# A change to a kernel

A Trainium2 kernel in Tile. Each change is traced through the code before it is run; then its result is given, and at the end why.

## The inputs

From the reference program:

~~~python
kernel_name = 'mk_perceiver_d4_seqx_r4_ac1f24'
~~~

The reference program's inputs, by name, type and shape:

~~~text
x: float32 [16, 64, 256]
ctx_768: float32 [16, 1024, 192]
mask_BxS2_bk0: bool [16, 1024]
L0_xattn_Wq: float32 [256, 256]
L0_xattn_Wk: float32 [256, 192]
L0_xattn_Wv: float32 [256, 192]
L0_xattn_Wo: float32 [256, 256]
L0_attn_ln_w: float32 [256]
L0_attn_ln_b: float32 [256]
L0_attn_in_proj_w: float32 [1288, 256]
L0_attn_conv_w: float32 [768, 4]
L0_attn_conv_b: float32 [768]
L0_attn_dt_bias: float32 [8]
L0_attn_A_log: float32 [8]
L0_attn_D: float32 [8]
L0_attn_norm_w: float32 [512]
L0_attn_out_proj_w: float32 [256, 512]
L0_ffn_gate_w: float32 [8, 256]
L0_ffn_up_w: float32 [8, 256, 256]
L0_ffn_up_b: float32 [8, 256]
L0_ffn_down_w: float32 [8, 256, 256]
L0_ffn_down_b: float32 [8, 256]
L0_ffn_sh_up_w: float32 [256, 256]
L0_ffn_sh_up_b: float32 [256]
L0_ffn_sh_down_w: float32 [256, 256]
L0_ffn_sh_down_b: float32 [256]
L1_xattn_Wq: float32 [256, 512]
L1_xattn_Wk: float32 [192, 512]
L1_xattn_Wv: float32 [192, 512]
L1_xattn_Wo: float32 [512, 256]
L1_xattn_bo: float32 [256]
L1_attn_norm_w: float32 [256]
L1_attn_in_proj_w: float32 [1024, 256]
L1_attn_in_proj_b: float32 [1024]
L1_attn_conv_w: float32 [512, 512, 4]
L1_attn_conv_b: float32 [512]
L1_attn_out_proj_w: float32 [256, 512]
L1_attn_out_proj_b: float32 [256]
L1_attn_A_log: float32 [512, 16]
L1_attn_D_param: float32 [512]
L1_attn_dt: float32 [512]
L1_attn_B_param: float32 [512, 16]
L1_attn_C_param: float32 [512, 16]
L1_ffn_gate_w: float32 [8, 256]
L1_ffn_w1: float32 [8, 256, 1024]
L1_ffn_b1: float32 [8, 1024]
L1_ffn_w2: float32 [8, 1024, 256]
L1_ffn_b2: float32 [8, 256]
L2_xattn_Wq: float32 [256, 512]
L2_xattn_Wk: float32 [192, 512]
L2_xattn_Wv: float32 [192, 512]
L2_xattn_Wo: float32 [512, 256]
L2_xattn_bo: float32 [256]
L2_attn_in_proj_w: float32 [1024, 256]
L2_attn_conv_w: float32 [512, 1, 4]
L2_attn_conv_b: float32 [512]
L2_attn_x_proj_w: float32 [48, 512]
L2_attn_dt_proj_w: float32 [512, 16]
L2_attn_dt_proj_b: float32 [512]
L2_attn_A_log: float32 [512, 16]
L2_attn_D: float32 [512]
L2_attn_norm_w: float32 [512]
L2_attn_out_proj_w: float32 [256, 512]
L2_ffn_gate_w: float32 [8, 256]
L2_ffn_correction_bias: float32 [8]
L2_ffn_Wg: float32 [8, 256, 128]
L2_ffn_Wu: float32 [8, 256, 128]
L2_ffn_Wd: float32 [8, 128, 256]
L2_ffn_Wg_s: float32 [256, 128]
L2_ffn_Wu_s: float32 [256, 128]
L2_ffn_Wd_s: float32 [128, 256]
L3_xattn_ln_x_g: float32 [192]
L3_xattn_ln_x_b: float32 [192]
L3_xattn_ln_l_g: float32 [256]
L3_xattn_ln_l_b: float32 [256]
L3_xattn_qn_g: float32 [64]
L3_xattn_kn_g: float32 [64]
L3_xattn_Wq: float32 [256, 256]
L3_xattn_Wkv: float32 [512, 192]
L3_xattn_Wlkv: float32 [512, 256]
L3_xattn_Wo: float32 [256, 256]
L3_xattn_bo: float32 [256]
L3_attn_Wq: float32 [256, 256]
L3_attn_Wk: float32 [256, 256]
L3_attn_Wv: float32 [256, 256]
L3_attn_Wo: float32 [256, 256]
L3_ffn_wg: float32 [256, 8]
L3_ffn_w1: float32 [8, 256, 1024]
L3_ffn_b1: float32 [8, 1024]
L3_ffn_w2: float32 [8, 1024, 256]
L3_ffn_b2: float32 [8, 256]
~~~

## The kernel

This version passes the check below. Parts that the changes do not touch are left out, as marked.

~~~python
from contextlib import ExitStack
import concourse.bass as bass
import concourse.tile as tile
from concourse import bass_utils, mybir
from concourse._compat import with_exitstack
from concourse.masks import make_identity
F32 = mybir.dt.float32
U8 = mybir.dt.uint8
AF = mybir.ActivationFunctionType
ALU = mybir.AluOpType
AX = mybir.AxisListType
PSUM = bass.MemoryType.PSUM
P = 128
B, TQ, D = 16, 64, 256
N = B * TQ
NT = N // P
S, C = 1024, 192
C1 = C - P
NKC = S // P
# ... lines 20 to 34 left out
    ("L3_xattn_ln_x_g", 2), ("L3_xattn_ln_x_b", 2), ("L3_xattn_ln_l_g", 2), ("L3_xattn_ln_l_b", 2),
    ("L3_xattn_qn_g", 1), ("L3_xattn_kn_g", 1),
    ("L3_ffn_b1", 64),
)
ROWS = Table(
    ("L0_ffn_sh_down_b", D), ("L1_xattn_bo", D), ("L1_attn_out_proj_b", D), ("L2_xattn_bo", D), ("L3_xattn_bo", D)
)
BCS = Table(("L0_attn_dt_bias", 8), ("L0_attn_A_log", 8), ("L0_attn_D", 8), ("L2_ffn_correction_bias", 8))
def bc(ap, axis, n):
    ap = ap.unsqueeze(axis)
    shape = list(ap.shape)
    shape[axis] = n
    return ap.to_broadcast(shape)
# ... lines 48 to 53 stand in the diff
        self.wpool = ctx.enter_context(tc.tile_pool(name="w", bufs=5))
        self.small = ctx.enter_context(tc.tile_pool(name="small", bufs=2))
        self.ident = self.const.tile([P, P], F32, name="ident")
        make_identity(nc, self.ident)
        self.ones = self.const.tile([P, P], F32, name="ones")
        nc.vector.memset(self.ones, 1.0)
        self.mhalf = self.const.tile([P, 64], F32, name="mhalf")
        nc.vector.memset(self.mhalf, -0.5)
        self.pcol = self.const.tile([P, COLS.n], F32, name="pcol")
        nc.scalar.dma_start(out=self.pcol, in_=a["pcol"])
        self.prow = self.const.tile([1, ROWS.n], F32, name="prow")
        nc.scalar.dma_start(out=self.prow, in_=a["prow"])
# ... lines 66 to 70 left out
        self.X = self.resid.tile([P, NT, D], F32, name="X")
        self.xn = self.resid.tile([P, NT, D], F32, name="xn")
        self.xnT = self.resid.tile([P, 2, N], F32, name="xnT")
    def make_masks(self):
        nc, const = self.nc, self.const
        self.leq = const.tile([P, P], F32, name="leq")
        nc.gpsimd.affine_select(
            out=self.leq, in_=self.ones, pattern=[[1, P]], compare_op=ALU.is_ge, fill=0.0, base=0, channel_multiplier=-1
        )
        self.gts = const.tile([P, P], F32, name="gts")
        nc.gpsimd.affine_select(
            out=self.gts, in_=self.ones, pattern=[[-1, P]], compare_op=ALU.is_gt, fill=0.0, base=0, channel_multiplier=1
# ... lines 83 to 87 left out
        nc.gpsimd.affine_select(
            out=self.lt8,
            in_=self.ones[:, 0:64].rearrange("p (e j) -> p e j", j=8),
# ... lines 91 to 97 left out
        lo, hi = COLS.at[name]
        return self.pcol[:p, lo + i : lo + i + n]
    def cols(self, name):
        lo, hi = COLS.at[name]
        return self.pcol[:, lo:hi]
    def row(self, name):
        lo, hi = ROWS.at[name]
        return self.prow[:, lo:hi]
    def bcast(self, name):
        lo, hi = BCS.at[name]
        return self.pbc[:, lo:hi]
    def w(self, src, shape, name):
# ... lines 110 to 117 stand in the diff
        else:
            self.nc.scalar.copy(out, in_)
    def rsqrt(self, out, in_, scale, eps, n):
        nc = self.nc
        t = self.small.tile([P, 64], F32, tag="rs", name="rs")
        p = out.shape[0]
        nc.gpsimd.tensor_scalar(t[:p, :n], in_, scale, eps, ALU.mult, ALU.add)
        nc.gpsimd.tensor_tensor(out, t[:p, :n], self.mhalf[:p, :n], ALU.pow)
    def layernorm(self, dst, src, eps=1e-5):
        nc = self.nc
        st = self.small.tile([P, NT, 6], F32, tag="st", name="st")
        mv = self.small.tile([P, NT, 2], F32, tag="mv", name="mv")
# ... lines 130 to 138 left out
    def to_T(self, dst, src, pool, tag, w=None, b=None):
        for g in range(2):
            for c in range(2):
                ps = pool.tile([P, 512], F32, tag=tag, name="psT")
                for k in range(4):
                    self.nc.tensor.transpose(
                        ps[:, k * P : (k + 1) * P], src[:, 4 * g + k, c * P : (c + 1) * P], self.ident
                    )
                out = dst[:, c, g * 512 : (g + 1) * 512]
                if w is None:
                    self.copy(c, out, ps)
                elif b is None:
# ... lines 151 to 153 left out
    def xattn_pools(self, es, L):
        tc = self.tc
        return (
            es.enter_context(tc.tile_pool(name=f"{L}one", bufs=1)),
            es.enter_context(tc.tile_pool(name=f"{L}two", bufs=2)),
            es.enter_context(tc.tile_pool(name=f"{L}thr", bufs=3)),
            es.enter_context(tc.tile_pool(name=f"{L}ps_s", bufs=2, space=PSUM)),
            es.enter_context(tc.tile_pool(name=f"{L}ps_t", bufs=2, space=PSUM)),
            es.enter_context(tc.tile_pool(name=f"{L}ps_o", bufs=1, space=PSUM)),
        )
    def load_ctxT(self, pool, b):
        cT = pool.tile([P, S + 512], F32, tag="cT", name="cT")
        self.nc.sync.dma_start(out=cT, in_=self.a["ctxT"][b])
        return cT[:, :S], cT[:, S:]
    def scores_exp(self, ps, pr, sm):
        nc = self.nc
        nm = self.small.tile([P, 1], F32, tag="nm", name="nm", bufs=4)
        nc.vector.tensor_reduce(nm, ps, AX.X, ALU.max, negate=True)
        nc.scalar.activation(pr, ps, AF.Exp, bias=nm, accum_out=sm)
    def transpose_keys(self, dst, pr, pool):
        for jh in range(2):
# ... lines 175 to 181 stand in the diff
        H = 16
        wq = self.w(a[f"{L}_Wq"].rearrange("(k p) n -> p k n", p=P), [P, 2, D], "wq")
        wk = self.w(a[f"{L}_Wk"].rearrange("(k p) n -> p k n", p=P), [P, 2, D], "wk")
        wv = self.w(a[f"{L}_Wv"].rearrange("(k p) n -> p k n", p=P), [P, 2, D], "wv")
        wo = self.w(a[f"{L}_Wo"].rearrange("(k p) n -> p k n", p=P), [P, 4, D], "wo")
        with ExitStack() as es:
            one, two, thr, ps_s, ps_t, ps_o = self.xattn_pools(es, L)
            own = one.tile([P, 2], F32, name="own")
            nc.vector.tensor_reduce(
                own, self.ident.rearrange("p (g h d) -> p h g d", h=2, d=16), AX.XY, ALU.add
            )
            nc.vector.tensor_scalar(own, own, 0.25, None, ALU.mult)
            eye2 = one.tile([P, TQ], F32, name="eye2")
            nc.gpsimd.tensor_tensor(eye2, self.ident[:, :TQ], self.ident[:, TQ:], ALU.add)
            spread = one.tile([P, 2, P], F32, name="spread")
            nc.gpsimd.memset(spread, 0.0)
            for e in range(2):
                for h in range(2):
                    c0 = 32 * (2 * e + h)
                    nc.gpsimd.memset(spread[64 * h : 64 * h + 64, e, c0 : c0 + 32], 1.0)
            vs = []
            for i in range(2):
                v = one.tile([P, NKC, H, 32], F32, name=f"v{i}")
                nc.gpsimd.memset(v, 0.0)
                vs.append(v)
            self.layernorm(self.xn, self.X)
            self.to_T(self.xnT, self.xn, ps_t, "t")
            qb = one.tile([P, 2, B, 2, TQ], F32, name="qb")
            for g in range(2):
                for m in range(2):
                    ps = ps_s.tile([P, 1024], F32, tag="s", name="psq")
                    for k in range(2):
                        self.mm(
                            ps[:, :512],
                            wq[:, k, m * P : (m + 1) * P],
                            self.xnT[:, k, g * 512 : (g + 1) * 512],
# ... lines 218 to 221 left out
                    bs = slice(g * 8, g * 8 + 8)
                    nc.vector.tensor_scalar(qb[:, m, bs, 0, :], src, own[:, 0:1], None, ALU.mult)
                    nc.scalar.mul(qb[:, m, bs, 1, :], src, own[:, 1:2])
            oT = None
            for b in range(B):
                c0, c1 = self.load_ctxT(two, b)
                kT = two.tile([P, 2, S], F32, tag="kT", name="kT")
                for m in range(2):
                    ps = ps_s.tile([P, S], F32, tag="s", name="psk")
                    ms = slice(m * P, (m + 1) * P)
                    for n in range(2):
                        cols = slice(n * 512, (n + 1) * 512)
                        self.mm(ps[:, cols], wk[:, 0, ms], c0[:, cols], True, False)
                    for n in range(2):
                        cols, rows = slice(n * 512, (n + 1) * 512), slice(n * 64, (n + 1) * 64)
                        self.mm(ps[:, cols], wk[rows, 1, ms], c1[rows, :], False, True)
                    nc.scalar.copy(kT[:, m, :], ps)
                v = vs[b % 2]
                for jh in range(2):
                    ps = ps_s.tile([P, 2, 2, D], F32, tag="s", name="psv")
                    for n in range(2):
                        for i in range(2):
                            j = 4 * n + 2 * jh + i
                            self.mm(ps[:, n, i], c0[:, j * P : (j + 1) * P], wv[:, 0, :], i == 0, False)
                    for i in range(2):
                        for n in range(2):
                            rows = slice(n * 64, (n + 1) * 64)
                            jj = 2 * jh + i
                            self.mm(
                                ps[:, n, i], c1[rows, jj * P : (jj + 1) * P], wv[rows, 1, :], False, i == 1
# ... lines 252 to 257 left out
                sums = two.tile([P, 2, 4], F32, tag="sums", name="sums")
                o = ps_o.tile([P, 4, TQ], F32, tag="o", name="o")
                for c in range(4):
                    pT = thr.tile([P, NKC, 2, P], F32, tag="pT", name="pT")
                    pss = [ps_s.tile([P, S], F32, tag="s", name="pss") for _ in range(2)]
                    m = c // 2
                    for n in range(2):
                        cols = slice(n * 512, (n + 1) * 512)
                        for e in range(2):
                            r = ((2 * c + e) % 4) * 32
                            ql = qb[r : r + 32, m, b].rearrange("p h q -> p (h q)")
                            self.mm(pss[e][:, cols], ql, kT[r : r + 32, m, cols])
                    for e in range(2):
                        pr = thr.tile([P, S], F32, tag="pr", name="pr")
                        self.scores_exp(pss[e], pr, sums[:, e, c : c + 1])
                        self.transpose_keys(pT[:, :, e, :], pr, ps_t)
                    for j in range(NKC):
                        for h in range(4):
                            self.mm(
                                o[32 * h : 32 * h + 32, c, :],
                                v[:, j, 4 * c + h, :],
                                pT[:, j, h // 2, (h % 2) * TQ : (h % 2 + 1) * TQ],
                                j == 0,
                                j == NKC - 1,
                            )
                ri = two.tile([P, 2, 4], F32, tag="ri", name="ri")
                nc.vector.reciprocal(ri, sums)
                rd = two.tile([P, 2, 4, TQ], F32, tag="rd", name="rd")
                nc.gpsimd.tensor_tensor(
                    rd.rearrange("p e c q -> p (e c) q"),
                    bc(eye2, 1, 8),
                    bc(ri.rearrange("p e c -> p (e c)"), 2, TQ),
                    ALU.mult,
                )
                pb = ps_o.tile([P, 4, TQ], F32, tag="pb", name="pb")
                for e in range(2):
                    self.mm(pb, spread[:, e, :], rd[:, e], e == 0, e == 1)
                rb = two.tile([P, 4, TQ], F32, tag="rb", name="rb")
                nc.scalar.copy(rb, pb)
                if b % 2 == 0:
                    oT = two.tile([P, 4, 2, TQ], F32, tag="oT", name="oT")
                nc.vector.tensor_tensor(oT[:, :, b % 2, :], o, rb, ALU.mult)
                if b % 2 == 1:
                    t = b // 2
                    ps = ps_s.tile([P, 1024], F32, tag="s", name="psy")
                    for c in range(4):
# ... lines 304 to 310 stand in the diff
        wv = self.w(a[f"{L}_Wv"].rearrange("(k p) n -> p k n", p=P), [P, 2, 512], "wv")
        wo = self.w(a[f"{L}_Wo"].rearrange("(k p) n -> p k n", p=P), [P, 4, D], "wo")
# ... lines 313 to 409 stand in the diff
        sm = self.small.tile([P, 1], F32, tag="sm", name="sm", bufs=4)
        ri = self.small.tile([P, 1], F32, tag="ri", name="ri", bufs=4)
        nc.vector.tensor_reduce(nm, ps, AX.X, ALU.max, negate=True)
        nc.scalar.activation(out, ps, AF.Exp, bias=nm, accum_out=sm)
        nc.vector.reciprocal(ri, sm)
        nc.vector.tensor_scalar(out, out, ri, None, ALU.mult)
    def mamba2(self):
        nc, tc, a = self.nc, self.tc, self.a
        L = "L0_attn"
        HD, NH = 64, 8
        w_in = a[f"{L}_in_proj_wT"].rearrange("(k p) n -> p k n", p=P)
        wx = self.w(w_in[:, :, 512:1280], [P, 2, 768], "wx")
        wz = self.w(w_in[:, :, 0:512], [P, 2, 512], "wz")
        wdt = self.w(w_in[:, :, 1280:1288], [P, 2, 8], "wdt")
        wo = self.w(a[f"{L}_out_proj_wT"].rearrange("(k p) n -> p k n", p=P), [P, 4, D], "wo")
        with ExitStack() as es:
            one = es.enter_context(tc.tile_pool(name=f"{L}one", bufs=1))
            two = es.enter_context(tc.tile_pool(name=f"{L}two", bufs=2))
            big = es.enter_context(tc.tile_pool(name=f"{L}big", bufs=2, space=PSUM))
            mid = es.enter_context(tc.tile_pool(name=f"{L}mid", bufs=4, space=PSUM))
            self.layernorm(self.xn, self.X)
            xn2 = one.tile([P, NT, D], F32, name="xn2")
            self.layernorm(xn2, self.xn)
            self.to_T(self.xnT, xn2, mid, "m", f"{L}_ln_w", f"{L}_ln_b")
            nc.gpsimd.tensor_tensor(self.X, self.X, self.xn, ALU.add)
            pdt = mid.tile([P, 512], F32, tag="m", name="pdt")
            for t in range(NT):
                for k in range(2):
                    self.mm(
                        pdt[:, t * NH : (t + 1) * NH], self.xnT[:, k, t * P : (t + 1) * P], wdt[:, k, :], k == 0, k == 1
# ... lines 440 to 442 left out
            nc.vector.tensor_tensor(
                dt,
                pdt[:, : NT * NH].rearrange("p (t h) -> p t h", h=NH),
                bc(self.bcast(f"{L}_dt_bias"), 1, NT),
# ... lines 447 to 451 left out
            nc.vector.tensor_tensor(dtA, dt, bc(eA, 1, NT), ALU.mult)
# ... lines 453 to 455 left out
            for i in range(2):
                xp = one.tile([P, B, TQ + 3], F32, name=f"xpad{i}")
                nc.gpsimd.memset(xp[:, :, 0:3], 0.0)
                xpads.append(xp)
            for c in (4, 5, 0, 1, 2, 3):
                ps = big.tile([P, N], F32, tag="b", name="psx")
                for n in range(2):
                    for k in range(2):
                        self.mm(
                            ps[:, n * 512 : (n + 1) * 512],
                            wx[:, k, c * P : (c + 1) * P],
                            self.xnT[:, k, n * 512 : (n + 1) * 512],
# ... lines 468 to 471 left out
            for t in range(NT):
                tok = slice(t * P, (t + 1) * P)
                px = mid.tile([P, 512], F32, tag="m", name="px")
                for c in range(4):
                    nc.tensor.transpose(px[:, c * P : (c + 1) * P], xc[:, c, tok], self.ident)
                xt = two.tile([P, NH, HD], F32, tag="xt", name="xt")
                nc.scalar.copy(xt, px.rearrange("p (h d) -> p h d", d=HD))
                pg = mid.tile([P, 512], F32, tag="m", name="pg")
                self.mm(pg[:, :P], xc[:, 4, tok], xc[:, 5, tok])
# ... lines 481 to 483 left out
                nc.gpsimd.tensor_tensor(vd, bc(self.gts, 1, NH), bc(dtA[:, t, :], 2, P), ALU.mult)
# ... lines 485 to 487 left out
                m = two.tile([P, NH, P], F32, tag="mm", name="m")
                nc.scalar.activation(m, pe.rearrange("p (h t) -> p h t", t=P), AF.Exp)
                nc.vector.tensor_tensor(m, m, bc(gm, 1, NH), ALU.mult)
                xd = two.tile([P, NH, HD], F32, tag="xd", name="xd")
                nc.gpsimd.tensor_tensor(xd, xt, bc(dt[:, t, :], 2, HD), ALU.mult)
# ... lines 493 to 495 left out
                nc.gpsimd.tensor_tensor(xt, xt, bc(self.bcast(f"{L}_D"), 2, HD), ALU.mult)
# ... lines 497 to 499 left out
                for k in range(2):
                    self.mm(pz, self.xnT[:, k, tok], wz[:, k, :], k == 0, k == 1)
# ... lines 502 to 508 left out
                pt = mid.tile([P, 512], F32, tag="m", name="pt")
                for c in range(4):
                    nc.tensor.transpose(pt[:, c * P : (c + 1) * P], y[:, c * P : (c + 1) * P], self.ident)
                yT = two.tile([P, 4, P], F32, tag="yT", name="yT")
                nc.vector.tensor_tensor(
                    yT, pt.rearrange("p (c t) -> p c t", t=P), bc(self.cols(f"{L}_norm_w"), 2, P), ALU.mult
                )
                po = mid.tile([P, 512], F32, tag="m", name="po")
                for c in range(4):
                    self.mm(po[:, :D], yT[:, c, :], wo[:, c, :], c == 0, c == 3)
                nc.vector.scalar_tensor_tensor(self.X[:, t, :], po[:, :D], rs, self.X[:, t, :], ALU.mult, ALU.add)
# ... lines 520 to 533 left out
    def dwconv(self, out, ps, xpad, pool, w, b, c):
        nc = self.nc
        nc.scalar.copy(xpad[:, :, 3:], ps.rearrange("p (b t) -> p b t", t=TQ))
        acc = pool.tile([P, B, TQ], F32, tag="cacc", name="cacc")
# ... lines 538 to 543 left out
    def mamba_conv(self):
        nc, tc, a = self.nc, self.tc, self.a
        L = "L1_attn"
        w_in = self.w(a[f"{L}_in_proj_wT"].rearrange("(k p) n -> p k n", p=P), [P, 2, 1024], "w_in")
        wc = [self.w(a[f"{L}_conv_wT"][c * P : (c + 1) * P], [P, 4, 512], f"wc{c}") for c in range(4)]
        wo = self.w(a[f"{L}_out_proj_wT"].rearrange("(k p) n -> p k n", p=P), [P, 4, D], "wo")
        with ExitStack() as es:
            one = es.enter_context(tc.tile_pool(name=f"{L}one", bufs=1))
            two = es.enter_context(tc.tile_pool(name=f"{L}two", bufs=2))
            big = es.enter_context(tc.tile_pool(name=f"{L}big", bufs=2, space=PSUM))
            mid = es.enter_context(tc.tile_pool(name=f"{L}mid", bufs=4, space=PSUM))
            def par(n):
                return self.cols(f"{L}_{n}")
# ... lines 557 to 564 left out
            nc.vector.reciprocal(dts, dts)
            nc.vector.tensor_scalar(A2, A2, -1.0, None, ALU.mult)
            nc.vector.tensor_tensor(la, A, bc(dts, 2, 16), ALU.mult)
            nc.scalar.activation(cb2, la2, AF.Exp)
            nc.vector.tensor_scalar(A2, A2, 1e-8, None, ALU.add)
            nc.vector.reciprocal(A2, A2)
# ... lines 571 to 576 left out
            for c in range(4):
                ap = two.tile([P, TQ, 16], F32, tag="ap", name="ap")
                nc.gpsimd.tensor_tensor(ap, bc(la[:, c, :], 1, TQ), bc(lr, 2, 16), ALU.mult)
                nc.scalar.activation(ap, ap, AF.Exp)
                nc.gpsimd.tensor_tensor(ap, ap, bc(cb[:, c, :], 1, TQ), ALU.mult)
                nc.vector.tensor_reduce(K[:, c, :], ap, AX.X, ALU.add)
            nc.vector.tensor_tensor(K[:, :, 0], K[:, :, 0], par("D_param"), ALU.add)
            self.layernorm(self.xn, self.X)
            nc.gpsimd.tensor_tensor(self.X, self.X, self.xn, ALU.add)
# ... lines 586 to 593 left out
            self.to_T(self.xnT, xr, mid, "m", f"{L}_norm_w")
            xp = one.tile([P, 4, B, TQ + 3], F32, name="xp")
            nc.gpsimd.memset(xp[:, :, :, 0:3], 0.0)
            gs = one.tile([P, 4, N], F32, name="gs")
            for c in range(8):
                ps = big.tile([P, N], F32, tag="b", name="psi")
                for n in range(2):
                    for k in range(2):
                        self.mm(
                            ps[:, n * 512 : (n + 1) * 512],
                            w_in[:, k, c * P : (c + 1) * P],
                            self.xnT[:, k, n * 512 : (n + 1) * 512],
# ... lines 606 to 616 left out
            for c in range(4):
# ... lines 618 to 628 left out
                xs = two.tile([P, B, TQ], F32, tag="xs", name="xs")
# ... lines 630 to 632 left out
                acc = two.tile([P, B, TQ], F32, tag="acc", name="acc")
# ... lines 634 to 639 left out
            self.out_proj(o, wo, mid, self.row(f"{L}_out_proj_b"))
    def out_proj(self, oT, wo, pool, bias=None, rs=None):
        nc = self.nc
        K = oT.shape[1]
        for t in range(NT):
            ps = pool.tile([P, 512], F32, tag="m", name="po")
            for c in range(K):
                self.mm(ps[:, :D], oT[:, c, t * P : (t + 1) * P], wo[:, c, :], c == 0, c == K - 1 and bias is None)
            if bias is not None:
                self.mm(ps[:, :D], self.ones[0:1, :], bias, False, True)
            X = self.X[:, t, :]
            if rs is None:
                nc.vector.tensor_tensor(X, X, ps[:, :D], ALU.add)
            else:
                nc.vector.scalar_tensor_tensor(X, ps[:, :D], rs[:, t : t + 1], X, ALU.mult, ALU.add)
    def mamba1(self):
        nc, tc, a = self.nc, self.tc, self.a
        L = "L2_attn"
        NS, Q, TK, G = 16, 4, 256, 4
# ... lines 659 to 661 left out
        wo = self.w(a[f"{L}_out_proj_wT"].rearrange("(k p) n -> p k n", p=P), [P, 4, D], "wo")
        with ExitStack() as es:
            one = es.enter_context(tc.tile_pool(name=f"{L}one", bufs=1))
            wA = one.tile([P, 4, NS], F32, name="wA")
            nc.scalar.activation(wA.rearrange("p c n -> p (c n)"), self.cols(f"{L}_A_log"), AF.Exp)
# ... lines 667 to 669 left out
            nc.gpsimd.tensor_copy(sel, bc(self.ident[:NS, :NS], 2, P))
            for c in range(4):
                nc.vector.tensor_scalar(dD[:, c, :], self.ident, self.col(f"{L}_D", c), None, ALU.mult)
                nc.vector.tensor_scalar(wo[:, c, :], wo[:, c, :], self.col(f"{L}_norm_w", c), None, ALU.mult)
# ... lines 674 to 681 left out
            big = proj.enter_context(tc.tile_pool(name=f"{L}big", bufs=2, space=PSUM))
            mid = proj.enter_context(tc.tile_pool(name=f"{L}mid", bufs=4, space=PSUM))
            self.layernorm(self.xn, self.X)
            self.to_T(self.xnT, self.xn, mid, "m")
            xpads = []
            for i in range(2):
                xp = pone.tile([P, B, TQ + 3], F32, name=f"xpad{i}")
                nc.gpsimd.memset(xp[:, :, 0:3], 0.0)
                xpads.append(xp)
            for c in range(8):
                ps = big.tile([P, N], F32, tag="b", name="psi")
                for n in range(2):
                    for k in range(2):
                        self.mm(
                            ps[:, n * 512 : (n + 1) * 512],
                            w_in[:, k, c * P : (c + 1) * P],
                            self.xnT[:, k, n * 512 : (n + 1) * 512],
# ... lines 699 to 706 left out
            for dst, r in ((xd, 0), (Cr, 2 * NS)):
                px = big.tile([P, N], F32, tag="b", name="px")
                for n in range(2):
                    cols = slice(n * 512, (n + 1) * 512)
                    for c in range(4):
                        self.mm(px[:NS, cols], wx[:, c, r : r + NS], u[:, c, cols], c == 0, c == 3)
# ... lines 713 to 723 left out
            nc.scalar.copy(Bt.rearrange("p t n -> p (t n)"), pB[:, : NT * NS])
            dls = [self.xn, self.xn, self.xnT, self.xnT]
            dls = [
# ... lines 727 to 729 left out
                for i, x in enumerate(dls)
            ]
            for c in range(4):
# ... lines 733 to 744 left out
                for hf in range(2):
                    pt = mid.tile([P, 512], F32, tag="m", name="ptd")
# ... lines 747 to 755 left out
            ps_b = es.enter_context(tc.tile_pool(name=f"{L}ps_b", bufs=3, space=PSUM))
# ... lines 757 to 766 left out
            for q in range(Q):
                tq = slice(q * TK, (q + 1) * TK)
                py = ps_y.tile([P, 2, 2, TK], F32, tag="y", name="py")
                for g in range(NS // G):
                    pc = ps_c.tile([P, 2, G, P], F32, tag="c", name="pc")
                    dBT = []
                    for t in range(2):
                        tt = 2 * q + t
# ... lines 775 to 780 left out
                    for cp in range(2):
# ... lines 782 to 784 left out
                        for ci in range(2):
# ... lines 786 to 795 left out
                            for t in range(2):
                                pb = ps_b.tile([P, G * P], F32, tag="b", name="pb")
# ... lines 798 to 826 left out
                for t in range(2):
                    tt = 2 * q + t
# ... lines 829 to 834 left out
    def rms(self, x, pool, heads, bufs=1):
# ... lines 836 to 838 left out
        p, j, h, _ = x.shape
# ... lines 840 to 844 left out
    def xattn3(self):
        nc, tc, a = self.nc, self.tc, self.a
        L = "L3_xattn"
        H, KT = 4, NKC + 1
        KEYS = KT * P
        wq = self.w(a[f"{L}_WqT"].rearrange("(k p) n -> p k n", p=P), [P, 2, D], "wq")
        wl = self.w(a[f"{L}_WlkvT"].rearrange("(k p) n -> p k n", p=P), [P, 2, 512], "wl")
        wx = self.w(a[f"{L}_WkvT"].rearrange("(k p) n -> p k n", p=P), [P, 2, 512], "wx")
        wo = self.w(a[f"{L}_WoT"].rearrange("(k p) n -> p k n", p=P), [P, 2, D], "wo")
        with ExitStack() as es:
# ... lines 855 to 858 left out
            ps_s = es.enter_context(tc.tile_pool(name=f"{L}ps_s", bufs=1, space=PSUM))
            d_off = dram.tile([B, KEYS], F32, name="d_off")
            mask8 = two.tile([B, S], U8, tag="pr", name="mask8")
            nc.scalar.dma_start(out=mask8, in_=a["mask"])
            off = two.tile([B, S], F32, tag="pr", name="off")
# ... lines 864 to 876 left out
            pb = mid.tile([P, 512], F32, tag="m", name="pbx")
# ... lines 878 to 898 left out
            for t in range(NT):
# ... lines 900 to 905 left out
                pt = mid.tile([P, 512], F32, tag="m", name="ptq")
# ... lines 907 to 928 left out
            oT = self.xn.rearrange("p t d -> p (t d)").rearrange("p (c n) -> p c n", c=2)
            pl = None
            for b in range(B):
                tok = slice(b * TQ, (b + 1) * TQ)
                own = slice(b % 2 * 64, b % 2 * 64 + 64)
                other = slice(64 - b % 2 * 64, 128 - b % 2 * 64)
                cx = one.tile([P, NKC, C], F32, tag="cx", name="cx")
                nc.sync.dma_start(out=cx, in_=a["ctxP"][b])
                c0, c1 = self.load_ctxT(two, b)
# ... lines 938 to 950 left out
                for j in range(NKC // 2):
                    pp = [mid.tile([P, 512], F32, tag="m", name="pkv") for _ in range(2)]
                    for n in range(2):
                        jj = 4 * n + j
# ... lines 955 to 958 left out
                    for n in range(2):
                        jj = 4 * n + j
# ... lines 961 to 981 left out
                for c in range(2):
                    for j0 in range(0, KT, 4):
                        pt = mid.tile([P, 512], F32, tag="m", name="ptk")
# ... lines 985 to 993 left out
                sums = self.small.tile([P, 2], F32, tag="sums", name="sums")
                for c in range(2):
                    ps = ps_s.tile([P, 3 * 512], F32, tag="s", name="pss")
                    ql = qb[:, c, b].rearrange("p h q -> p (h q)")
                    for n0 in range(0, KEYS, 512):
                        cols = slice(n0, min(n0 + 512, KEYS))
                        self.mm(ps[:, cols], ql, kT[:, c, cols])
                    pr = two.tile([P, KEYS], F32, tag="pr", name="pr")
# ... lines 1002 to 1006 left out
                    pT = two.tile([P, KT, P], F32, tag="pT", name="pT")
                    for j0 in range(0, KT, 4):
                        pt = mid.tile([P, 512], F32, tag="m", name="ptp")
# ... lines 1010 to 1026 left out
                ri = self.small.tile([P, 2], F32, tag="ri2", name="ri2")
                nc.vector.reciprocal(ri, sums)
                rd = two.tile([P, 2, TQ], F32, tag="rd", name="rd")
                nc.gpsimd.tensor_tensor(rd, bc(eye2, 1, 2), bc(ri, 2, TQ), ALU.mult)
                pb = mid.tile([P, 512], F32, tag="m", name="pb")
                self.mm(pb[:, :P], same, rd)
                rb = two.tile([P, 2, TQ], F32, tag="rb", name="rb")
# ... lines 1034 to 1036 left out
    def attn3(self):
        nc, tc, a = self.nc, self.tc, self.a
        L = "L3_attn"
        H, HD = 16, 16
# ... lines 1041 to 1043 left out
        wv = self.w(a[f"{L}_Wv"].rearrange("(k p) n -> p k n", p=P), [P, 2, D], "wv")
        wo = self.w(a[f"{L}_Wo"].rearrange("(k p) n -> p k n", p=P), [P, 4, D], "wo")
        with ExitStack() as es:
# ... lines 1047 to 1049 left out
            ps_s = es.enter_context(tc.tile_pool(name=f"{L}ps_s", bufs=1, space=PSUM))
            ps_o = es.enter_context(tc.tile_pool(name=f"{L}ps_o", bufs=1, space=PSUM))
# ... lines 1052 to 1065 left out
            for t in range(NT):
                tok = slice(t * P, (t + 1) * P)
# ... lines 1068 to 1082 left out
                for i in range(2):
                    pt = mid.tile([P, 4, P], F32, tag="m", name="pt")
# ... lines 1085 to 1100 left out
                for g in range(8):
                    c, h = divmod(2 * g, 4)
                    for b in range(2):
                        ql = qb[:, c, b, h : h + 2, :].rearrange("p h q -> p (h q)")
                        self.mm(ps[:, g, b, :], ql, ka[:, c, b * TQ : (b + 1) * TQ])
                pr = two.tile([P, 8, 2, TQ], F32, tag="pr", name="pr")
# ... lines 1107 to 1113 left out
                pT = two.tile([P, 8, 2, TQ], F32, tag="pT", name="pT")
# ... lines 1115 to 1123 left out
                oT = two.tile([P, 4, P], F32, tag="oT", name="oT")
# ... lines 1125 to 1136 left out
        ps = pool.tile([P, 512], F32, tag=tag, name="pgate")
# ... lines 1138 to 1150 left out
        m = self.small.tile([P, NT], F32, tag="g2", name="g2")
# ... lines 1152 to 1205 left out
    def moe_pools(self, es, L):
        tc = self.tc
        return (
            es.enter_context(tc.tile_pool(name=f"{L}one", bufs=1)),
            es.enter_context(tc.tile_pool(name=f"{L}two", bufs=2)),
            es.enter_context(tc.tile_pool(name=f"{L}big", bufs=2, space=PSUM)),
            es.enter_context(tc.tile_pool(name=f"{L}mid", bufs=4, space=PSUM)),
# ... lines 1213 to 1215 left out
        L = "L0_ffn"
# ... lines 1217 to 1261 left out
        L = "L1_ffn"
# ... lines 1263 to 1278 left out
        L = "L2_ffn"
# ... lines 1280 to 1327 left out
        L = "L3_ffn"
# ... lines 1329 to 1340 left out
            before = one.tile([P, 2 * NT, 8], F32, name="before")
# ... lines 1342 to 1384 left out
    L = "L0_xattn"
# ... lines 1386 to 1389 left out
    for L in ("L1_xattn", "L2_xattn"):
# ... lines 1391 to 1394 left out
    L = "L0_attn"
    d[f"{L}_in_proj_wT"] = i[f"{L}_in_proj_w"].T
    d[f"{L}_out_proj_wT"] = i[f"{L}_out_proj_w"].T
    L = "L1_attn"
# ... lines 1399 to 1401 left out
    L = "L2_attn"
# ... lines 1403 to 1478 left out
~~~

## The check

Each version is built for the chip and then run in the instruction-level simulator with its race detector on. The run must end, and the outputs must be finite and agree with the reference within bounds. A version can fail by a data race, a semaphore race, a deadlock, NaN or inf, wrong values, a read of memory that it has not written, or a refusal by the build. The simulator fills memory that was never written with NaN and refuses most reads of bytes that still belong to an earlier tile. Tile gives a tile its slot at its first write; tiles of one tag take their slots in the order in which the code first writes them, while other ready work may be reordered; a deadlock over slots is found when the kernel is built. The race detector takes semaphore waits and drains, with what follows from them, as order. Queue order serves between TensorE's matmuls and transposes, except in the row-tile case below; on another engine it does not order a compute instruction's write after an earlier compute instruction's read, whatever the distance. It also counts as data races, when nothing orders them, two engines on one PSUM bank and 32-partition quadrant, reads included; two matmuls from different row tiles of one tiling mode into one bank and quadrant; and two Pool instructions in which different Q7 cores both read or both write the same 16 partitions, the cores being counted from each operand's start partition. A wait on an engine's compute instruction covers its earlier compute instructions. Most reads of SBUF or PSUM bytes last written under another tensor's name are refused, padding included.

## Change 1, to the kernel above

~~~diff
--- before.py
+++ after.py
@@ -48,6 +48,7 @@
 class Net:
     def __init__(self, ctx, tc, a):
         self.ctx, self.tc, self.nc, self.a = ctx, tc, tc.nc, a
+        self.set_order(False)
         nc = self.nc
         self.const = ctx.enter_context(tc.tile_pool(name="const", bufs=1))
         self.resid = ctx.enter_context(tc.tile_pool(name="resid", bufs=1))
@@ -110,8 +111,18 @@
         t = self.wpool.tile(shape, F32, tag="w", name=name)
         self.nc.gpsimd.dma_start(out=t, in_=src)
         return t
+    def in_order(self, ins):
+        if self.ordered:
+            if self.last_pe is not None:
+                order = mybir.DependencyInfo(mybir.DependencyClass.NoSync, mybir.DependencyReason.DATA)
+                self.tc.add_manual_dep(ins.ins, self.last_pe, order, reason="in_order")
+            self.last_pe = ins.ins.name
+    def set_order(self, on):
+        self.ordered, self.last_pe = on, None
     def mm(self, out, lhsT, rhs, start=True, stop=True):
-        self.nc.tensor.matmul(out, lhsT=lhsT, rhs=rhs, start=start, stop=stop)
+        self.in_order(self.nc.tensor.matmul(out, lhsT=lhsT, rhs=rhs, start=start, stop=stop))
+    def tr(self, out, in_):
+        self.in_order(self.nc.tensor.transpose(out, in_, self.ident))
     def copy(self, i, out, in_):
         if i % 2 == 0:
             self.nc.vector.tensor_copy(out, in_)
@@ -175,7 +186,7 @@
             pt = pool.tile([P, 512], F32, tag="t", name="pst")
             for j in range(4):
                 jj = jh * 4 + j
-                self.nc.tensor.transpose(pt[:, j * P : (j + 1) * P], pr[:, jj * P : (jj + 1) * P], self.ident)
+                self.tr(pt[:, j * P : (j + 1) * P], pr[:, jj * P : (jj + 1) * P])
             self.copy(jh, dst[:, jh * 4 : jh * 4 + 4, :], pt.rearrange("p (j q) -> p j q", q=P))
     def xattn_direct(self, L):
         nc, a = self.nc, self.a
@@ -304,7 +315,7 @@
                         self.mm(ps[:, :D], oT[:, c].rearrange("p b q -> p (b q)"), wo[:, c, :], c == 0, c == 3)
                     nc.vector.tensor_tensor(self.X[:, t, :], self.X[:, t, :], ps[:, :D], ALU.add)
     def xattn_folded(self, L):
-        nc, a = self.nc, self.a
+        nc, tc, a = self.nc, self.tc, self.a
         H, DK = 8, 64
         wq = self.w(a[f"{L}_Wq"].rearrange("(k p) n -> p k n", p=P), [P, 2, 512], "wq")
         wkT = self.w(a[f"{L}_WkT"].rearrange("(k p) n -> p k n", p=P), [P, 4, 2 * P], "wkT")
@@ -313,97 +324,139 @@
         G, G2 = 8, 4
         T, T2 = G * TQ, G2 * TQ
         with ExitStack() as es:
-            one, two, thr, ps_s, ps_t, ps_o = self.xattn_pools(es, L)
+            one = es.enter_context(tc.tile_pool(name=f"{L}one", bufs=1))
+            two = es.enter_context(tc.tile_pool(name=f"{L}two", bufs=2))
+            thr = es.enter_context(tc.tile_pool(name=f"{L}thr", bufs=3))
+            ps_s = es.enter_context(tc.tile_pool(name=f"{L}ps_s", bufs=2, space=PSUM))
+            ps_t = es.enter_context(tc.tile_pool(name=f"{L}ps_t", bufs=2, space=PSUM))
+            ps_o = es.enter_context(tc.tile_pool(name=f"{L}ps_o", bufs=1, space=PSUM))
             self.layernorm(self.xn, self.X)
             self.to_T(self.xnT, self.xn, ps_t, "t")
-            for g in range(B // G):
+            self.set_order(True)
+            qws, ctxs, cxs, sums, pTs, outs, ocs = {}, {}, {}, {}, {}, {}, {}
+            def queries(g, m):
+                if m == 0:
+                    qws[g] = two.tile([P, 2, G, H, TQ], F32, tag="qw", name="qw", bufs=1)
                 tok = slice(g * T, (g + 1) * T)
-                qw = one.tile([P, 2, G, H, TQ], F32, tag="qw", name="qw")
-                for m in range(4):
-                    qT = two.tile([P, T], F32, tag="qT", name="qT")
-                    ps = ps_t.tile([P, T], F32, tag="t", name="psq")
-                    for k in range(2):
-                        self.mm(ps, wq[:, k, m * P : (m + 1) * P], self.xnT[:, k, tok], k == 0, k == 1)
-                    nc.scalar.mul(qT, ps, float(DK**-0.5))
-                    pss = [ps_s.tile([P, 1024], F32, tag="s", name="psqw") for _ in range(2)]
+                qT = two.tile([P, T], F32, tag="qT", name="qT")
+                ps = ps_t.tile([P, T], F32, tag="t", name="psq")
+                for k in range(2):
+                    self.mm(ps, wq[:, k, m * P : (m + 1) * P], self.xnT[:, k, tok], k == 0, k == 1)
+                nc.scalar.mul(qT, ps, float(DK**-0.5))
+                pss = [ps_s.tile([P, 1024], F32, tag="s", name="psqw") for _ in range(2)]
+                for i in range(2):
+                    for hh in range(2):
+                        r = slice(hh * DK, (hh + 1) * DK)
+                        self.mm(pss[hh][:, i * 512 : (i + 1) * 512], wkT[r, m, i * P : (i + 1) * P], qT[r, :])
+                for hh in range(2):
                     for i in range(2):
-                        for hh in range(2):
-                            r = slice(hh * DK, (hh + 1) * DK)
-                            self.mm(pss[hh][:, i * 512 : (i + 1) * 512], wkT[r, m, i * P : (i + 1) * P], qT[r, :])
-                    for hh in range(2):
+                        self.copy(
+                            i,
+                            qws[g][:, i, :, 2 * m + hh, :],
+                            pss[hh][:, i * 512 : (i + 1) * 512].rearrange("p (b q) -> p b q", q=TQ),
+                        )
+            def load(b):
+                ctxs[b] = self.load_ctxT(two, b)
+                cxs[b] = two.tile([P, NKC, C], F32, tag="cx", name="cx")
+                nc.sync.dma_start(out=cxs[b], in_=a["ctxP"][b])
+                pTs[b] = two.tile([P, NKC, 512], F32, tag="pT", name="pT")
+                sums[b] = two.tile([P, 4], F32, tag="sums", name="sums")
+            def scores(b, r):
+                if r == 0:
+                    load(b)
+                c0, c1 = ctxs[b]
+                qw = qws[b // G]
+                ps = ps_s.tile([P, S], F32, tag="s", name="pss")
+                ql = [qw[:, i, b % G, 2 * r : 2 * r + 2, :].rearrange("p h q -> p (h q)") for i in range(2)]
+                for n in range(2):
+                    cols = slice(n * 512, (n + 1) * 512)
+                    self.mm(ps[:, cols], ql[0], c0[:, cols], True, False)
+                for n in range(2):
+                    cols, rows = slice(n * 512, (n + 1) * 512), slice(n * 64, (n + 1) * 64)
+                    self.mm(ps[:, cols], ql[1][rows], c1[rows, :], False, True)
+                pr = thr.tile([P, S], F32, tag="pr", name="pr")
+                self.scores_exp(ps, pr, sums[b][:, r : r + 1])
+                return pr
+            def values(b, r):
+                if r == 0:
+                    outs[b] = [ps_o.tile([P, 512], F32, tag=n, name=n) for n in ("o0", "o1")]
+                o0, o1 = outs[b]
+                for j in (2 * r, 2 * r + 1):
+                    self.mm(o0, cxs[b][:, j, 0:P], pTs[b][:, j, :], j == 0, j == NKC - 1)
+                for j in (2 * r, 2 * r + 1):
+                    rows = slice((j % 2) * 64, (j % 2 + 1) * 64)
+                    self.mm(o1[rows, :], cxs[b][:, j, P:C], pTs[b][:, j, :], j < 2, j >= NKC - 2)
+            def diag(b):
+                ri = two.tile([P, 4], F32, tag="ri", name="ri")
+                nc.vector.reciprocal(ri, sums[b])
+                rd = one.tile([P, 4, P], F32, tag="rd", name="rd")
+                nc.gpsimd.tensor_tensor(rd, bc(self.ident, 1, 4), bc(ri, 2, P), ALU.mult)
+                return rd
+            def divide(b, rd):
+                pb = ps_t.tile([P, 512], F32, tag="t", name="pb")
+                self.mm(pb, self.ones, rd)
+                rb = one.tile([P, 512], F32, tag="rb", name="rb")
+                nc.scalar.copy(rb, pb)
+                if b % G2 == 0:
+                    ocs[b // G2] = one.tile([P, 2, H, T2], F32, tag="oc", name="oc")
+                ts = slice(b % G2 * TQ, (b % G2 + 1) * TQ)
+                for i, o in enumerate(outs[b]):
+                    nc.vector.tensor_tensor(
+                        ocs[b // G2][:, i, :, ts],
+                        o.rearrange("p (h q) -> p h q", q=TQ),
+                        rb.rearrange("p (h q) -> p h q", q=TQ),
+                        ALU.mult,
+                    )
+            def output(g2):
+                oc = ocs[g2]
+                oT = one.tile([P, 4, T2], F32, tag="oT", name="oT")
+                for mp in range(2):
+                    ps = ps_t.tile([P, 2, T2], F32, tag="t", name="pso")
+                    for mi in range(2):
                         for i in range(2):
-                            self.copy(
-                                i,
-                                qw[:, i, :, 2 * m + hh, :],
-                                pss[hh][:, i * 512 : (i + 1) * 512].rearrange("p (b q) -> p b q", q=TQ),
-                            )
-                for bi in range(G):
-                    b = g * G + bi
-                    c0, c1 = self.load_ctxT(two, b)
-                    cx = two.tile([P, NKC, C], F32, tag="cx", name="cx")
-                    nc.sync.dma_start(out=cx, in_=a["ctxP"][b])
-                    bo2 = bi % G2
-                    if bo2 == 0:
-                        oc = one.tile([P, 2, H, T2], F32, tag="oc", name="oc")
-                    pT = two.tile([P, NKC, 512], F32, tag="pT", name="pT")
-                    sums = two.tile([P, 4], F32, tag="sums", name="sums")
-                    for r in range(4):
-                        ps = ps_s.tile([P, S], F32, tag="s", name="pss")
-                        ql = [qw[:, i, bi, 2 * r : 2 * r + 2, :].rearrange("p h q -> p (h q)") for i in range(2)]
-                        for n in range(2):
-                            cols = slice(n * 512, (n + 1) * 512)
-                            self.mm(ps[:, cols], ql[0], c0[:, cols], True, False)
-                        for n in range(2):
-                            cols, rows = slice(n * 512, (n + 1) * 512), slice(n * 64, (n + 1) * 64)
-                            self.mm(ps[:, cols], ql[1][rows], c1[rows, :], False, True)
-                        pr = thr.tile([P, S], F32, tag="pr", name="pr")
-                        self.scores_exp(ps, pr, sums[:, r : r + 1])
-                        self.transpose_keys(pT[:, :, r * P : (r + 1) * P], pr, ps_t)
-                    o0 = ps_o.tile([P, 512], F32, tag="o0", name="o0")
-                    o1 = ps_o.tile([P, 512], F32, tag="o1", name="o1")
-                    for j in range(NKC):
-                        self.mm(o0, cx[:, j, 0:P], pT[:, j, :], j == 0, j == NKC - 1)
-                    for j in range(NKC):
-                        rows = slice((j % 2) * 64, (j % 2 + 1) * 64)
-                        self.mm(o1[rows, :], cx[:, j, P:C], pT[:, j, :], j < 2, j >= NKC - 2)
-                    ri = two.tile([P, 4], F32, tag="ri", name="ri")
-                    nc.vector.reciprocal(ri, sums)
-                    rd = one.tile([P, 4, P], F32, tag="rd", name="rd")
-                    nc.gpsimd.tensor_tensor(rd, bc(self.ident, 1, 4), bc(ri, 2, P), ALU.mult)
-                    pb = ps_t.tile([P, 512], F32, tag="t", name="pb")
-                    self.mm(pb, self.ones, rd)
-                    rb = one.tile([P, 512], F32, tag="rb", name="rb")
-                    nc.scalar.copy(rb, pb)
-                    ts = slice(bo2 * TQ, (bo2 + 1) * TQ)
-                    for i, o in enumerate((o0, o1)):
-                        nc.vector.tensor_tensor(
-                            oc[:, i, :, ts],
-                            o.rearrange("p (h q) -> p h q", q=TQ),
-                            rb.rearrange("p (h q) -> p h q", q=TQ),
-                            ALU.mult,
-                        )
-                    if bo2 == G2 - 1:
-                        oT = one.tile([P, 4, T2], F32, tag="oT", name="oT")
-                        for m in range(4):
-                            ps = ps_s.tile([P, 1024], F32, tag="s", name="pso")
-                            for i in range(2):
-                                for hh in range(2):
-                                    h = 2 * m + hh
-                                    self.mm(
-                                        ps[hh * DK : (hh + 1) * DK, :T2],
-                                        wv[:, i, h * DK : (h + 1) * DK],
-                                        oc[:, i, h, :],
-                                        i == 0,
-                                        i == 1,
-                                    )
-                            self.copy(m, oT[:, m, :], ps[:, :T2])
-                        for tt in range(T2 // P):
-                            t = ((b + 1 - G2) * TQ) // P + tt
-                            ps = ps_s.tile([P, 1024], F32, tag="s", name="psy")
-                            for m in range(4):
-                                self.mm(ps[:, :D], oT[:, m, tt * P : (tt + 1) * P], wo[:, m, :], m == 0, False)
-                            self.mm(ps[:, :D], self.ones[0:1, :], self.row(f"{L}_bo"), False, True)
-                            nc.vector.tensor_tensor(self.X[:, t, :], self.X[:, t, :], ps[:, :D], ALU.add)
+                            for hh in range(2):
+                                h = 4 * mp + 2 * mi + hh
+                                self.mm(
+                                    ps[hh * DK : (hh + 1) * DK, mi, :],
+                                    wv[:, i, h * DK : (h + 1) * DK],
+                                    oc[:, i, h, :],
+                                    i == 0,
+                                    i == 1,
+                                )
+                    self.copy(mp, oT[:, 2 * mp : 2 * mp + 2, :], ps)
+                for tt in range(T2 // P):
+                    t = g2 * T2 // P + tt
+                    ps = ps_t.tile([P, 512], F32, tag="t", name="psy")
+                    self.mm(ps[:, :D], self.ones[0:1, :], self.row(f"{L}_bo"), True, False)
+                    for m in range(4):
+                        self.mm(ps[:, :D], oT[:, m, tt * P : (tt + 1) * P], wo[:, m, :], False, m == 3)
+                    nc.vector.tensor_tensor(self.X[:, t, :], self.X[:, t, :], ps[:, :D], ALU.add)
+            for m in range(4):
+                queries(0, m)
+            steps = [(b, r) for b in range(B) for r in range(4)]
+            pr = scores(0, 0)
+            for i, (b, r) in enumerate(steps):
+                ahead = steps[i + 1] if i + 1 < len(steps) else None
+                if ahead and ahead[0] % G == 0 and ahead[1] == 0:
+                    for m in range(4):
+                        queries(ahead[0] // G, m)
+                nxt = scores(*ahead) if ahead else None
+                if r == 0 and b > 0:
+                    rd = diag(b - 1)
+                self.transpose_keys(pTs[b][:, :, r * P : (r + 1) * P], pr, ps_t)
+                if b > 0:
+                    values(b - 1, r)
+                    if r == 3:
+                        divide(b - 1, rd)
+                if r == 0 and b % G2 == 0 and b > 0:
+                    output(b // G2 - 1)
+                pr = nxt
+            rd = diag(B - 1)
+            for r in range(4):
+                values(B - 1, r)
+            divide(B - 1, rd)
+            output(B // G2 - 1)
+            self.set_order(False)
     def softmax(self, out, ps):
         nc = self.nc
         nm = self.small.tile([P, 1], F32, tag="nm", name="nm", bufs=4)
~~~

### Trace

1. The diff, hunk by hunk.
 - `__init__`: `self.set_order(False)` sets `ordered` and `last_pe`.
 - New `in_order`, `set_order` and `tr`; `mm` now passes its instruction through `in_order`.
 - `transpose_keys` uses `self.tr`; PSUM tag "t", one bank per tile.
 - `xattn_folded` gains `tc`, and its pools are opened by hand with the same names, bufs and spaces.
 - The body becomes `queries`, `load`, `scores`, `values`, `diag`, `divide` and `output`. Tag "qw" moves to pool `two` with `bufs=1`. `pso` and `psy` move from tag "s" to tag "t". The bias matmul now comes first. A loop over 64 steps `(b, r)` runs scores one step ahead and values one batch behind.

2. Order helper. `add_manual_dep(ins.ins, self.last_pe, order, ...)` takes an instruction, a name and a NoSync record. `last_pe` holds a name, or None for the first call. Each edge points from a later TensorE instruction to an earlier one, so these edges alone form no cycle. `to_T` runs before `set_order(True)` and calls `nc.tensor.transpose` directly, outside the chain. `set_order(False)` precedes every `mm` call because it is in `__init__`. This closes.

3. PSUM space. `ps_s` is 2 x 4 KiB = 4 banks, `ps_t` is 2 x 1, and `ps_o` has o0 and o1, 2 banks. The sum is 8. `pso` is `[P, 2, T2]` with T2 = 256, which is 512 fp32, one bank. `psy` is `[P, 512]`, one bank. SBUF: qw is 2·8·8·64·4 = 32,768 bytes with one buffer in either pool, and the other SBUF shapes and counts are unchanged. Closed.

4. Does the fixed TensorE order deadlock against slots? Take step (b,3), where `scores(b+1,0)` calls `load(b+1)`.
 - cT has 2 slots. cT(b+1) replaces cT(b-1), last read in `scores(b-1,3)`, earlier in the chain.
 - cx(b+1) needs the slot of cx(b-1), still to be read by `values(b-1,3)` later in this step. `scores(b+1,0)` reads only cT, whose DMA is written before that of cx. So TensorE goes on through `transpose_keys` and `values(b-1,3)`, and only then can the cx DMA go. The first reader of cx(b+1) is `values(b+1,0)`, at step (b+2,0). No cycle.
 - pT(b+1) is first written by the copy at step (b+1,0), after `values(b-1,3)` at step (b,3).
 - sums(b+1) is first written at step (b,3); sums(b-1) was last read by `diag(b-1)` at step (b,0).
 - o0 and o1 have one slot each. outs(b) starts at step (b+1,0), and outs(b-1) is read by `divide(b-1)` at step (b,3), before it.
 - qw: `queries(1,0)` runs at step (7,3). The last reader of qws[0] is `scores(7,3)`, issued at step (7,2).
 - pr has three slots with at most two live. rd is written at (b,0) and read at (b,3).
 All of these close.

5. PSUM flags and row tiles. In `scores`, the K=64 matmuls with rows 0:64 and 64:128 write banks 0 and 1 of ps respectively. In `queries`, hh = 0 and hh = 1 write different pss tiles. In `values`, o1 starts for j = 0 on rows 0:64 and for j = 1 on rows 64:128; the Trainium skill's PSUM page says first_mm clears bits per bank and quadrant, so the two halves stay independent. In `output`, mi = 1 starts with i = 0 after mi = 0 has finished on the same quadrants; the start clears bits and not data, so the finished columns stay. In `psy` the K=1 bias matmul has `True, False` and the K=128 matmuls follow with `False, m == 3`, one group in TensorE order, of different row extents (not one tiling mode). Closed.

6. When is `oc` written? `divide` has `if b % G2 == 0: ocs[b // G2] = one.tile(...)` and writes `ocs[b // G2][:, i, :, ts]` with `ts = slice(b % G2 * TQ, (b % G2 + 1) * TQ)`. The calls come from `if b > 0: values(b - 1, r)` and, inside it, `if r == 3: divide(b - 1, rd)`.
 - step (1,3): divide(0), columns 0:64 of ocs[0].
 - step (2,3): divide(1), columns 64:128.
 - step (3,3): divide(2), columns 128:192.
 - step (4,3): divide(3), columns 192:256.

7. When is `oc` read? `if r == 0 and b % G2 == 0 and b > 0: output(b // G2 - 1)` fires at (4,0), (8,0) and (12,0). At (4,0) it calls `output(0)`. Question: has divide(3) been traced by then? At (4,0) only `values(3,0)` has just run, a quarter of batch 3's sum over the keys. divide(3) is three steps later, at (4,3). So ocs[0] holds columns 0:192 and nothing in 192:256.

8. `output(0)` passes `oc[:, i, h, :]`, all 256 columns, as the moving operand. Its matmuls therefore read columns 192:256 of every i and h. Could Tile delay the read until divide(3)? Tile follows dependencies in traced order: the read precedes the write, so divide(3) is held behind the read as a write after a read. The TensorE chain also places the `output(0)` matmuls before `values(3,1)`, without which divide(3) cannot exist. No schedule supplies those bytes.

9. What is in those bytes? The tile is the first one of tag "oc" in this pool. They were never written as `oc`: either untouched memory, or bytes last written under the name of a tile from an earlier layer, since this layer's pools open after earlier ones closed. Either way it is a read of unwritten or foreign bytes. With wholly untouched memory the cause is the same read.

10. Later trips. `output(1)` at (8,0) lacks divide(7), and `output(2)` at (12,0) lacks divide(11). `output(3)` comes after `divide(B - 1, rd)` and is complete. Slot check: ocs[1] is first written by divide(4) at (5,3), after divide(3), the last accessor of ocs[0]. So the early output adds no deadlock. `psy` for t = 1 covers batches 2 and 3, so X would also be wrong for batch 3.

11. Remaining places. In `divide`, o0 and o1 are read by VectorE after `values(b-1,3)`, while `pb` is in a `ps_t` bank of its own and is read by ScalarE. In `diag`, GpSimd touches only ident, ri and rd, all in SBUF. No PSUM operand goes to it. Nothing here is met earlier.

12. Weighing. Slots, banks and flags close. The fault in steps 6 to 8 is certain on every schedule: output is called one batch too early and reads a quarter of `oc` that no instruction has written. The forecast is that the simulator refuses this read in the first `xattn_folded` layer.

Verdict before the run: it reads memory that it has not written, or goes out of bounds (chance of passing: 3 in 100).

### Result

The version read memory that it had not written, or went out of bounds.

~~~text
RuntimeError: Attempt to read data for sbuf tensor oc_7288 (id: 660) accessed memory that's potentially conflicting with
  - xn2_5660 (line 484, id: 466)
  - combT_6480 (line 1225, id: 589)
~~~

## Trying a fix

Steps 7 to 9 found it: `output(0)` reads `oc_7288` (id: 660) before `divide(3)` fills columns 192:256. Those bytes still carry `xn2_5660` (line 484, id: 466) and `combT_6480` (line 1225, id: 589). `output` must follow `divide` at `r == 3`.

~~~diff
--- before.py
+++ after.py
@@ -449,5 +449,5 @@
                     if r == 3:
                         divide(b - 1, rd)
-                if r == 0 and b % G2 == 0 and b > 0:
+                if r == 3 and b % G2 == 0 and b > 0:
                     output(b // G2 - 1)
                 pr = nxt
~~~

At (4,3), (8,3) and (12,3), `divide(b - 1, rd)` is traced immediately before `output`, so all 256 columns of `oc` are written. The next `oc` is first written by `divide` at (5,3), (9,3) and (13,3), so its one slot suffices. `pb`, `pso` and `psy` take tag "t" in turn, with every earlier reader independent of later TensorE work. PSUM stays at 8 banks. A hidden race or deadlock elsewhere in the reordered layer is the remaining risk. Chance of passing: 87 in 100.

The patched version passed the check.

The run confirms that calling `output` after `divide(b - 1, rd)` closes the refused read; the patched version was not run on a chip. The patch cures the fault and keeps the pipeline. It gives up distance: in the TensorE chain nothing stands between the `pb` matmul and `output`, so TensorE must wait there for `rb` and the last `oc` multiplies. Any point before the next batch's `divide` would also serve.

## Why change 1 failed

The deciding rule is the check's: most reads of bytes last written under another tensor's name are refused, this one among them, and Tile follows the traced order, so a read traced before its write is not moved behind it. Before the change, `if bo2 == G2 - 1` ran the projection in the same batch as the last write of `oc`, after it.

A chip would be harmed: by the code, the projection would take stale numbers for batches 3, 7 and 11 and add the result to `self.X` (not run).

The trace in hindsight. The forecast was right; steps 6 to 8 decided it. Step 9 left open whether the bytes were untouched or foreign; the message settles that they are foreign. The passing run leaves the slot, bank and ordering doubts of steps 2 to 5 without a failure in the simulator; the patched version keeps all of those lines.

To carry over. When a loop is pipelined so that a producer runs a batch behind, recompute the trigger of every consumer that gathers several batches: list the step of the last partial write and the step of the whole-tile read, and compare them.
